# A change to a kernel

A Trainium2 kernel in raw Bass. Each change is traced through the code before it is run; then its result is given, and at the end why.

## The inputs

From the reference program:

~~~python
kernel_name = 'mk_adj_preln_d2_adj_r2_7977ea'
_drawn_inputs = setup_inputs
def setup_inputs(seed: int=0):
    np.random.seed(seed)
    _w = jnp.asarray
    def _rec_inputs():
        import jax
        import jax.numpy as jnp
        _gk = jax.random.key(seed)
        x = -0.0005207 + 1.001 * jax.random.normal(jax.random.fold_in(_gk, 1), (8192, 128), jnp.float32)
        _a = jax.random.bernoulli(jax.random.fold_in(_gk, 2), 0.000976562, (8192, 8192))
        adj = _a.astype(jnp.int32)
        return (x, adj)
    x, adj = _rec_inputs()
    def _L0_gnn_setup():
        import jax, jax.numpy as jnp
        import numpy as np
        N, D, H = (4096, 128, 128)
        KEEP_RATIO = 0.5
        TEMP = 1.0
        COS_EPS = 0.0001
        NEG = -9000000000000000.0
        def _cos_normalize(x):
            n = jnp.linalg.norm(x, axis=-1, keepdims=True)
            return x / jnp.maximum(n, COS_EPS)
        key = jax.random.key(seed)
        k1, k2, k3, k4 = jax.random.split(key, 4)
        features = jax.random.normal(k1, (N, D), dtype=jnp.float32)
        adj = jax.random.randint(k2, (N, N), 0, 2, dtype=jnp.int32)
        Wq = jax.random.normal(k3, (H, D), dtype=jnp.float32) * 0.001
        Wk = jax.random.normal(k4, (H, D), dtype=jnp.float32) * 0.001
        return {'features': features, 'adj': adj, 'Wq': Wq, 'Wk': Wk}
    _L0_gnn_all = _L0_gnn_setup()
    _L0_gnn_in = {k: v for k, v in _L0_gnn_all.items() if k in ('Wq', 'Wk')}
    del _L0_gnn_all
    def _L1_gnn_setup():
        import jax, jax.numpy as jnp
        import numpy as np
        N = 4096
        D_IN = 128
        D_OUT = 128
        NEG_INF = -9000000000000000.0
        key = jax.random.key(seed)
        k1, k2, k3, k4 = jax.random.split(key, 4)
        node_features = jax.random.normal(k1, (N, D_IN), dtype=jnp.float32)
        adjacency_matrix = jax.random.randint(k2, (N, N), 0, 2, dtype=jnp.int32)
        W = jax.random.normal(k3, (D_OUT, D_IN), dtype=jnp.float32) / np.sqrt(D_IN)
        b_W = jnp.zeros((D_OUT,), dtype=jnp.float32)
        a_vec = jax.random.normal(k4, (2 * D_OUT,), dtype=jnp.float32) / np.sqrt(2 * D_OUT)
        b_a = jnp.zeros((1,), dtype=jnp.float32)
        return {'node_features': node_features, 'adjacency_matrix': adjacency_matrix, 'W': W, 'b_W': b_W, 'a_vec': a_vec, 'b_a': b_a}
    _L1_gnn_all = _L1_gnn_setup()
    _L1_gnn_in = {k: v for k, v in _L1_gnn_all.items() if k in ('W', 'b_W', 'a_vec', 'b_a')}
    del _L1_gnn_all
    return {'x': x, 'adj': adj, 'L0_gnn_Wq': _L0_gnn_in['Wq'], 'L0_gnn_Wk': _L0_gnn_in['Wk'], 'L1_gnn_W': _L1_gnn_in['W'], 'L1_gnn_b_W': _L1_gnn_in['b_W'], 'L1_gnn_a_vec': _L1_gnn_in['a_vec'], 'L1_gnn_b_a': _L1_gnn_in['b_a']}
def setup_inputs(seed=0):
    import zlib
    import numpy as np
    out = dict(_drawn_inputs(seed))
    spreads = {'L1_gnn_b_W': (0.0, 0.1)}
    factors = {}
    for name, (base, spread) in spreads.items():
        noise = np.random.default_rng([zlib.crc32(name.encode()), seed]).standard_normal(out[name].shape)
        drawn = base * np.exp(spread * noise) if base else spread * noise
        out[name] = jnp.asarray(drawn.astype(out[name].dtype))
    for name, factor in factors.items():
        out[name] = (out[name] * factor).astype(out[name].dtype)
    return out
~~~

## The kernel

This version passes the check below. Parts that the changes do not touch are left out, as marked.

~~~python
import concourse.bass as bass
from concourse import mybir
from contextlib import ExitStack
class Chain:
    def __init__(self, eng, sem):
        self.eng, self.sem, self.at, self.n = eng, sem, 0, 0
    def __call__(self, instruction):
        self.n += 1
        instruction.then_inc(self.sem, 1)
        self.eng.wait_ge(self.sem, self.at + self.n)
    def add(self, instruction):
        self.n += 1
        instruction.then_inc(self.sem, 1)
        return self.n
    def wait(self, n):
        self.eng.wait_ge(self.sem, self.at + n)
    def loop(self, i, first, per):
        self.start, self.first, self.per = self.at + self.n, first, per
        self.at, self.n = self.start + (i - first) * per, 0
    def ended(self, end):
        assert self.n == self.per, (self.n, self.per)
        self.at, self.n = self.start + (end - self.first) * self.per, 0
def peel(eng, link, first, end, body):
    before = link.n if link else 0
# ... lines 25 to 32 left out
def adjacency_layers(nc, x, adj, wq, wk, w, b_w, a_vec, b_a, out):
    fp32, fp16, bf16, i32, fp8 = mybir.dt.float32, mybir.dt.float16, mybir.dt.bfloat16, mybir.dt.int32, mybir.dt.float8e4
    ALU, ACT, AX = mybir.AluOpType, mybir.ActivationFunctionType, mybir.AxisListType
    N, D = x.shape
    P = 128
# ... lines 38 to 49 left out
    S, K = 24, 5
    QT, C = 8, 27
    NQ = T // QT
    SPAN = ((0, 4), (2, 8), (5, 11), (8, 14), (12, 18), (15, 21), (18, 24), (21, 27))
    GIVEN = (range(0, 4), range(4, 8), range(8, 11), range(11, 14), range(14, 18), range(18, 21), range(21, 24), range(24, 27))
    SETS = ((range(0, 2), range(2, 4)), (range(4, 6), range(6, 8)), (range(8, 11),), (range(11, 14),),
            (range(14, 16), range(16, 18)), (range(18, 21),), (range(21, 24),), (range(24, 27),))
    MOST, WIDE = 4, 6 * P
# ... lines 58 to 62 left out
    ROW = D + 2
    CODE, ID, OFF, REC = D, D + S, D + S + 1, D + S + 2
    EPS, COS_EPS, LEAK, KEEP = 1e-5, 1e-4, 0.2, 0.5
# ... lines 66 to 73 left out
    tab0 = nc.dram_tensor("tab0", (N + 1, ROW), fp32).ap()
    tab1 = nc.dram_tensor("tab1", (N + 1, ROW), fp32).ap()
# ... lines 76 to 87 left out
    ctx = ExitStack()
    with ctx:
        def sb(name, shape, dt=fp32):
            return ctx.enter_context(nc.sbuf_tensor(name, shape, dt))
        def sem(name):
            return ctx.enter_context(nc.semaphore(name))
# ... lines 94 to 99 left out
        column, checks = sb("column", [P, 1]), sb("checks", [P, 3 + 2 * QT])
# ... lines 101 to 105 left out
        wa = sb("wa", [P, ROW])
# ... lines 107 to 117 left out
        A_W = RING * PIECE + T * REC + (GR * K + CR) * ROW + CR * REC
# ... lines 119 to 127 left out
        G = [take(K * ROW).rearrange("p (s c) -> p s c", s=K) for _ in range(GR)]
        Gc = take(CR * ROW).rearrange("p (s c) -> p s c", s=CR)
        Ec = take(CR * REC).rearrange("p (s c) -> p s c", s=CR)
        ring_i = [r.bitcast(i32) for r in ring]
        ring8 = [r.bitcast(fp8).rearrange("p (n b) -> p n b", b=4)[:, :, 0] for r in ring]
        pos[0] = g_at
        hst = [take(TB * ROW).rearrange("p (s c) -> p s c", s=TB) for _ in range(HR)]
        hT = [take(TB * D).rearrange("p (s c) -> p s c", s=TB) for _ in range(2)]
        assert pos[0] <= g_at + (GR * K + CR) * ROW
        prod = [sb(f"prod{p}", [P, SLOTS, D]) for p in range(2)]
        qksq = [prod[p][:, 0:2 * TB, :] for p in range(2)]
        wraw = prod[0][:, 0:3, :].rearrange("p s c -> p (s c)")
        diag = [sb(f"diag{p}", [P, K, D]) for p in range(DR)]
        brow = prod[0][0:1, 3:5, :].rearrange("p s c -> p (s c)")[:, 0:D + 1]
        Wc = sb("Wc", [P, 9, P])
        W = [[Wc[:, c, :] for c in range(6)],
             [*(Wc[:, c, :] for c in range(6, 9)), *(proj[:, c * D:(c + 1) * D] for c in range(3))]]
        meanb = Wc[:, 0, :]
        R = [sb(f"R{p}", [P, WIDE]) for p in range(2)]
        score = [sb(f"score{p}", [P, SLOTS]) for p in range(2)]
        weight = [sb(f"weight{p}", [P, SLOTS]) for p in range(4)]
        h2, hT2, tw = sb("h2", [P, 2, D]), sb("hT2", [P, 2 * D]), sb("tw", [P, 2, ROW])
        bst, mv = sb("bst", [P, TB, 6]), [sb(f"mv{p}", [P, TB, 2]) for p in range(8)]
        mv2 = [sb(f"mv2{p}", [P, 2, 2]) for p in range(2)]
        lnv, root0, newton, eps = sb("lnv", [P, 2]), sb("root0", [P, 2]), sb("newton", [P, 2]), sb("eps", [P, 1])
        eps_kept = sb("eps_kept", [P, 1])
        deviation, norm = [sb(f"deviation{p}", [P, TB]) for p in range(4)], [sb(f"norm{p}", [P, 2 * TB]) for p in range(2)]
        norm2, rnorm = [sb(f"norm2{p}", [P, 2 * TB]) for p in range(2)], [sb(f"rnorm{p}", [P, 2 * TB]) for p in range(4)]
        den = [sb(f"den{p}", [P, 1]) for p in range(2)]
        top = sb("top", [P, 2, 2, TOP])
        keys = sb("keys", [P, 2, HALF])
        edge_row = R[0][0:1, 0:2 * ROW].rearrange("p (a c) -> p a c", a=2)
        FLAT = 4 * TOP
        keyi, wi = sb("keyi", [P, FLAT], i32), sb("wi", [P, FLAT], i32)
        wpos = sb("wpos", [P, 2, 2 * TOP])
        left = [sb(f"left{r}", [P, FLAT])[:, :] for r in range(ROUNDS)]
        tbit = [sb(f"tbit{r}", [P, FLAT], i32) for r in range(ROUNDS - 1)]
        expo = [sb(f"expo{r}", [P, 2, 2 * TOP], i32) for r in range(ROUNDS - 1)]
        expo.append(keyi[:, :].rearrange("p (a s) -> p a s", a=2))
        cand = sb("cand", [P, 2, ROUNDS, 2 * TOP])
# ... lines 168 to 174 stand in the diff
        def spread(a, n):
            return a.unsqueeze(2).to_broadcast([P, a.shape[1], n])
        def repeat(a, n):
            return a.unsqueeze(1).to_broadcast([P, n, a.shape[1]])
        s_w, s_const, s_cpool, s_cdve = sem("weights_loaded"), sem("constants_made"), sem("pool_chain"), sem("const_chain")
        s_wt, s_edge, s_edged = sem("weights_multiplied"), sem("edge_rows_stored"), sem("edge_rows_made")
        s_asum, s_wcopied = sem("avec_summed"), sem("weights_copied")
        s_x = [sem(f"x_loaded_{b}") for b in range(8)]
        s_adj = [sem(f"adj_loaded_{r}") for r in range(RING)]
        s_piece = sem("piece_folded")
        def load_piece(sp, m):
            t, f = m // PIECES, m % PIECES
            sp.dma_start(ring_i[m % RING], adj_b[t // TB, t % TB, :, f * PIECE:(f + 1) * PIECE]).then_inc(s_adj[m % RING], 16)
        def loads_sync(sp):
            def load_x(b):
                sp.dma_start(res[:, 8 * b:8 * b + 8, :].rearrange("p (b s) c -> p b s c", s=TB),
                             x_b[:, 2 * b:2 * b + 2, :, :]).then_inc(s_x[b], 16)
            load_x(0)
            for k, m in enumerate((wq, wk, w)):
                sp.dma_start(wraw[:, k * D:(k + 1) * D], m).then_inc(s_w, 16)
            sp.dma_start(avec[:, 0:1], a_vec[D:2 * D].rearrange("(p o) -> p o", o=1)).then_inc(s_w, 16)
            sp.dma_start(avec[:, 1:2], a_vec[0:D].rearrange("(p o) -> p o", o=1)).then_inc(s_w, 16)
            sp.dma_start(bcol[:, :], b_w.rearrange("(p o) -> p o", o=1)).then_inc(s_w, 16)
            sp.dma_start(brow[:, 0:D], b_w.rearrange("(o p) -> o p", o=1)).then_inc(s_w, 16)
            sp.dma_start(brow[:, D:D + 1], b_a.rearrange("(o p) -> o p", o=1)).then_inc(s_w, 16)
            for b in range(1, 4):
                load_x(b)
            for m in range(RING):
                load_piece(sp, m)
            for b in range(4, 8):
                load_x(b)
            sp.wait_ge(s_edged, 1)
            for p, tab in enumerate((tab0, tab1)):
                sp.dma_start(tab[0:1, :], edge_row[:, p, :]).then_inc(s_edge, 16)
        def constants_gpsimd(pool):
            link = Chain(pool, s_cpool)
            link(nc.gpsimd.memset(ident[:, :], 0.0))
            nc.gpsimd.affine_select(out=ident[:, :], in_=ident[:, :], compare_op=ALU.not_equal,
                                    fill=1.0, base=0, pattern=[[-1, P]], channel_multiplier=1).then_inc(s_const, 1)
            nc.gpsimd.memset(column[:, :], 1.0).then_inc(s_const, 1)
# ... lines 215 to 233 left out
        def weights_tensor(pe):
            pe.wait_ge(s_const, 2)
            pe.wait_ge(s_w, 128)
            nc.tensor.transpose(ps[3][:, 0:D], wraw[:, 0:D], ident[:, :])
            nc.tensor.transpose(ps[3][:, D:2 * D], wraw[:, D:2 * D], ident[:, :])
            nc.tensor.matmul(ps[3][:, 2 * D:3 * D], wraw[:, D:2 * D], wraw[:, 0:D], start=True, stop=True).then_inc(s_wt, 1)
            nc.tensor.transpose(ps[7][:, 0:D], wraw[:, 2 * D:3 * D], ident[:, :])
            nc.tensor.matmul(ps[7][:, D:D + 2], wraw[:, 2 * D:3 * D], avec[:, :], start=True, stop=True)
            nc.tensor.matmul(ps[7][:, 2 * D:3 * D], column[0:1, 0:1].to_broadcast([1, P]), brow[0:1, 0:D], start=True, stop=True)
            pe.wait_ge(s_asum, 1)
            nc.tensor.matmul(ps[7][:, 3 * D:3 * D + 1], bcol[:, 0:1].to_broadcast([P, P]), asum[:, :], start=True, stop=False)
            nc.tensor.matmul(ps[7][:, 3 * D:3 * D + 1], column[0:1, 0:1].to_broadcast([1, P]), brow[0:1, D:D + 1], start=False,
                             stop=True).then_inc(s_wt, 1)
        def constants_vector(dve, link):
# ... lines 248 to 260 left out
            for b in range(BITS):
                nc.vector.tensor_scalar(fold[:, b, :], ident[:, :], float(1 << (POS + b + ONE8)), None,
                                        ALU.mult).then_inc(s_cdve, 1)
        MADE = 2 + HR + 2 + QT + BITS
        def weights_vector(dve):
# ... lines 266 to 268 left out
            nc.vector.tensor_scalar(proj[:, 0:2 * D], ps[3][:, 0:2 * D], 1.0 / KEEP, None, ALU.mult).then_inc(s_wcopied, 1)
            nc.vector.tensor_scalar(proj[:, 2 * D:3 * D], ps[3][:, 2 * D:3 * D], KEEP ** -2, None,
                                    ALU.mult).then_inc(s_wcopied, 1)
            dve.wait_ge(s_wt, 2)
            nc.vector.tensor_copy(wa[:, :], ps[7][:, 0:ROW]).then_inc(s_wcopied, 1)
            nc.vector.tensor_copy(bias[:, :], ps[7][:, 2 * D:3 * D]).then_inc(s_wcopied, 1)
            nc.vector.tensor_copy(c0[:, :], ps[7][:, 3 * D:3 * D + 1]).then_inc(s_wcopied, 1)
        COPIED = 5
        class Second:
# ... lines 278 to 298 left out
            def vector_stats(self, dve, link, i):
                dve.wait_ge(self.root, 2 * i + 2)
                link(nc.vector.tensor_tensor(newton[:, :], root0[:, :], root0[:, :], ALU.mult))
                link(nc.vector.scalar_tensor_tensor(out=newton[:, :], in0=mv2[i % 2][:, :, 1], scalar=EPS, in1=newton[:, :],
                                                    op0=ALU.add, op1=ALU.mult))
                link(nc.vector.tensor_scalar(newton[:, :], newton[:, :], -0.5, 1.5, ALU.mult, ALU.add))
                two = slice(2 * i, 2 * i + 2)
                link(nc.vector.tensor_tensor(rstd_all[:, two], newton[:, :], root0[:, :], ALU.mult))
                nc.vector.scalar_tensor_tensor(out=nb_all[:, two], in0=mv2[i % 2][:, :, 0], scalar=-1.0, in1=rstd_all[:, two],
                                               op0=ALU.mult, op1=ALU.mult).then_inc(self.stats, 1)
# ... lines 309 to 330 left out
            def tensor_pr(self, pe, i):
                pe.wait_ge(self.hT, i + 1)
                for p in range(2):
                    last = nc.tensor.matmul(second_ps[:, p * 256:p * 256 + ROW], hT2[:, p * D:(p + 1) * D], wa[:, :],
                                            start=True, stop=True)
                last.then_inc(self.pr, 1)
            def scalar_rows(self, act, i):
                act.wait_ge(self.pr, i + 1)
                if i >= 1:
                    act.wait_ge(self.stored, 16 * i)
                got_ps = second_ps.rearrange("p (s c) -> p s c", s=2)
                nc.scalar.activation(tw[:, :, 0:D + 1], got_ps[:, :, 0:D + 1], ACT.Copy).then_inc(self.rows, 1)
                nc.scalar.activation(s1_all[:, 2 * i:2 * i + 2], got_ps[:, :, D + 1], ACT.Identity,
                                     bias=c0[:, :]).then_inc(self.rows, 1)
                act.wait_ge(self.rows, 2 * i + 2)
                act.dma_start(self.rows_at(tab1, 2 * i, 2), tw[:, :, :]).then_inc(self.stored, 16)
            def all_stored(self, eng):
                eng.wait_ge(self.stored, 16 * PAIRS)
        s_var, s_dev, s_n2, s_nrm = sem("t0_variances"), sem("t0_deviations"), sem("t0_norms2"), sem("t0_norms")
        s_ln, s_h, s_tr, s_hT = sem("t0_stats"), sem("t0_h"), sem("t0_transposed"), sem("t0_hT")
        s_qk, s_k, s_sq, s_rows, s_kp = sem("t0_qk"), sem("t0_k"), sem("t0_squares"), sem("t0_rows"), sem("t0_keys")
        s_tst, s_kc, s_res0 = [sem(f"t0_stored_{p}") for p in range(HR)], sem("t0_keys_copied"), sem("t0_residuals")
        s_free, s_n, s_off = sem("keys_free"), sem("spill_counts"), sem("spill_offsets")
        s_took = sem("spill_offsets_taken")
        s_R, s_E, s_Eev, s_idx = sem("owner_mask"), sem("owner_rows"), sem("owner_rows_copied"), sem("shared_idx_written")
        s_own, s_last = sem("own_idx_written"), sem("last_own_gathered")
        s_g = [[sem(f"{tag}_gathered_{q}") for q in range(GR)] for tag in ("own", "spill")]
        s_prod, s_red, s_ex = sem("l0_products"), sem("l0_scores"), sem("l0_weights")
        s_dg, s_W, s_pv, s_fin = sem("l0_diag"), sem("l0_spill_weights"), sem("l0_weighted"), sem("l0_finished")
        s_ch0, s_flagT, s_flag, s_miss = sem("l0_chain"), sem("flag_transposed"), sem("flag_set"), sem("flag_columns")
        second = Second("second", block_rows_of)
        pos[0] = 0
        R1 = [take(WIDE) for _ in range(4)]
        mask = [take(WIDE // 2).bitcast(bf16) for _ in range(MASKS1)]
        sc = [take(K + WIDE) for _ in range(2)]
        WT = [take(WIDE).rearrange("p (s c) -> p s c", c=P) for _ in range(2)]
        outb = [take(D) for _ in range(4)]
        assert pos[0] <= RING * PIECE
        pos[0] = g_at
        GO = [take(K * ROW).rearrange("p (s c) -> p s c", s=K) for _ in range(GR1)]
        GS = take(CR1 * ROW).rearrange("p (s c) -> p s c", s=CR1)
        rest = [h2[:, p, :] for p in range(2)]
# ... lines 373 to 381 stand in the diff
        s_go = [*s_g[0], *s_g[1][0:GR1 - GR]]
        go_before = [16 * K * len(range(q, T, GR)) for q in range(GR)]
        go_before[(T - 1) % GR] -= 16 * (K - 3)
        go_before += [16 * sum(len(GIVEN[t % QT]) for t in range(q, T, GR)) for q in range(GR)]
        s_gs = [sem(f"l1_spill_gathered_{u}") for u in range(QT)]
        s_T, s_sc, s_ex1, s_tr1 = sem("l1_edge_scores"), sem("l1_scores"), sem("l1_exp"), sem("l1_weights_transposed")
        s_WT, s_dg1, s_pv1, s_rows1 = sem("l1_spill_weights"), sem("l1_diag"), sem("l1_weighted"), sem("l1_rows")
        s_out = [sem(f"l1_stored_{q}") for q in range(4)]
        def span(t):
            first, end = SPAN[t % QT]
            return first, end - first
        def runs(t):
            g, n = C * (t // QT) + GIVEN[t % QT][0], len(GIVEN[t % QT])
            a = min(n, CR - g % CR)
            return [(0, a, g % CR)] + ([(a, n, 0)] if a < n else [])
        def shared(t, c):
            v = t if c in GIVEN[t % QT] else t - 1
            return v, K + c - GIVEN[v % QT][0], (C * (t // QT) + c) % CR
        def paired(t):
            return sum(PAIRED) * (t // QT) + sum(PAIRED[0:t % QT])
        def sets(t):
            return sum(map(len, SETS)) * (t // QT) + sum(map(len, SETS[0:t % QT]))
        def made(t):
            return 2 * t + sum(len(runs(v)) for v in range(t))
        def red(t):
            return K * t + C * (t // QT) + GIVEN[t % QT][0]
        def spilled(t):
            return 16 * sum(len(GIVEN[v % QT]) for v in range(t % GR, t + 1, GR))
# ... lines 410 to 416 stand in the diff
            e, n = (C * (t // QT) + GIVEN[t % QT][0]) % CR1, len(GIVEN[t % QT])
            a = min(n, CR1 - e)
            return [(0, a, e)] + ([(a, n, 0)] if a < n else [])
        def spreads(t):
            return sum(len(on_ring(v)) for v in range(t))
        def masks1_scalar(act, t):
            first, n = span(t)
            r, m = R1[t % 4][:, 0:n * P], mask[t % MASKS1][:, 0:n * P]
            if t >= MASKS1:
                act.wait_ge(s_taken, taken(t - MASKS1 + 1))
            nc.scalar.activation(r, iota[:, 0:n * P], ACT.Abs, bias=middle[:, t:t + 1]).then_inc(s_R1, 1)
            act.wait_ge(s_R1, 2 * t + 1)
            nc.scalar.activation(m, r, ACT.Relu, bias=reach[:, t:t + 1], scale=OUT).then_inc(s_R1, 1)
        def lists_sync(sp):
            for t in range(T):
                sp.wait_ge(s_rows1, t + 1)
                sp.dma_start(out_b[t // TB, t % TB], outb[t % 4]).then_inc(s_out[t % 4], 16)
            for q in range(4):
                sp.wait_ge(s_out[q], 16 * (T // 4))
        def lists_gpsimd(pool):
            second.all_stored(pool)
            for t in range(T):
                (h, u), q = divmod(t, QT), t % GR1
                if t >= GR1:
                    pool.wait_ge(s_pv1, t - GR1 + 1)
                for c in GIVEN[u]:
                    pool.indirect_dma_start(
                        out=GS[:, (C * h + c) % CR1, :], out_offset=None, in_=tab1,
                        in_offset=bass.IndirectOffsetOnAxis(ap=idx_shared[:, h, c:c + 1], axis=0),
                        bounds_check=None).then_inc(s_gs[u], 16)
                for s in range(K):
                    pool.indirect_dma_start(
                        out=GO[q][:, s, :], out_offset=None, in_=tab1,
                        in_offset=bass.IndirectOffsetOnAxis(ap=idx_own[:, t, s:s + 1], axis=0),
                        bounds_check=None).then_inc(s_go[q], 16)
        def lists_tensor(pe):
            pe.wait_ge(s_hm, 1)
            nc.tensor.matmul(mean_ps[:, 0:D], hmean[:, 0:1].to_broadcast([P, P]), wa[:, 0:D], start=True,
# ... lines 455 to 464 stand in the diff
                p, (first, n) = t % 2, span(t)
                pe.wait_ge(s_ex1, t + 1)
                if t >= 1:
                    pe.wait_ge(s_WT, 2 * t)
                for c in range(n):
                    last = nc.tensor.transpose(WT_ps[c // 4][:, c % 4 * P:(c % 4 + 1) * P],
                                               sc[p][:, K + c * P:K + (c + 1) * P], ident[:, :])
                last.then_inc(s_tr1, 1)
            def weighted(t):
                p, q, h, (first, n) = t % 2, t % GR1, t // QT, span(t)
                pe.wait_ge(s_dg1, t + 1)
                pe.wait_ge(s_WT, 2 * t + 2)
                if t >= 2:
                    pe.wait_ge(s_rows1, t - 1)
                for s in range(K + n):
                    lhs = diag[p][:, s, :] if s < K else WT[p][:, s - K, :]
                    rhs = GO[q][:, s, :] if s < K else GS[:, (C * h + first + s - K) % CR1, :]
                    last = nc.tensor.matmul(out_ps[p][:, 0:ROW], lhs, rhs, start=s == 0, stop=s == K + n - 1)
                last.then_inc(s_pv1, 1)
            edge_scores(0)
            edge_scores(1)
            for t in range(T):
                transposes(t)
                if t + 2 < T:
                    edge_scores(t + 2)
                weighted(t)
        def lists_scalar(act):
            def copy_weights(t):
                p, (first, n) = t % 2, span(t)
                act.wait_ge(s_tr1, t + 1)
                if t >= 2:
                    act.wait_ge(s_pv1, t - 1)
                for b in range(2):
                    m = min(n - 4 * b, 4)
                    if m > 0:
                        last = nc.scalar.copy(WT[p][:, 4 * b:4 * b + m, :],
                                              WT_ps[b][:, 0:m * P].rearrange("p (s c) -> p s c", s=m))
                        last.then_inc(s_WT, 1 if n > 4 else 2)
            def own_weights(t):
                p, (first, n) = t % 2, span(t)
                act.wait_ge(s_sc, t + 1)
                nc.scalar.activation(sc[p][:, 0:K + n * P], sc[p][:, 0:K + n * P], ACT.Exp,
# ... lines 507 to 510 left out
                for s in range(K):
                    last = nc.scalar.activation(diag[p][:, s, :], ident[:, :], ACT.Copy, scale=sc[p][:, s:s + 1])
                last.then_inc(s_dg1, 1)
# ... lines 514 to 516 left out
                if t >= 1:
                    copy_weights(t - 1)
                if t < T:
                    own_weights(t)
                if t + AT1 < T:
                    masks1_scalar(act, t + AT1)
        def lists_vector(dve):
            link = Chain(dve, s_ch1)
            def spread_scores(t):
                h, u = divmod(t, QT)
                dve.wait_ge(s_gs[u], 16 * len(GIVEN[u]) * (h + 1))
                for a, b, e in on_ring(t):
                    nc.vector.tensor_tensor(on_diag[t % 2][:, a:b, :], repeat(ident[:, :], b - a),
                                            spread(GS[:, e:e + b - a, D], P), ALU.mult).then_inc(s_spread, 1)
            def finish(t):
                p = t % 2
                link(nc.vector.scalar_tensor_tensor(out=rest[p], in0=meanb[:, :], scalar=none_all[:, t:t + 1],
                                                    in1=res[:, t, :], op0=ALU.mult, op1=ALU.add))
                link.add(nc.vector.tensor_tensor(rest[p], rest[p], bias[:, :], ALU.add))
                dve.wait_ge(s_pv1, t + 1)
                d = share[:, p:p + 1]
                link(nc.vector.tensor_scalar(d, out_ps[p][:, ONE:ONE + 1], none_all[:, t:t + 1], None, ALU.add))
                link(nc.vector.reciprocal(d, d))
                link(nc.vector.tensor_tensor(d, d, some_all[:, t:t + 1], ALU.mult))
                if t >= 4:
                    dve.wait_ge(s_out[t % 4], 16 * (t // 4))
                nc.vector.scalar_tensor_tensor(out=outb[t % 4], in0=out_ps[p][:, 0:D], scalar=d, in1=rest[p],
                                               op0=ALU.mult, op1=ALU.add).then_inc(s_rows1, 1)
            dve.wait_ge(second.hT, PAIRS)
            nc.vector.tensor_reduce(hmean[:, :], hsum[:, :], AX.X, ALU.add).then_inc(s_hm, 1)
            dve.wait_ge(s_mean, 1)
            link(nc.vector.tensor_scalar(meanb[:, :], mean_ps[:, 0:D], 1.0 / N, None, ALU.mult))
            spread_scores(0)
            spread_scores(1)
            for t in range(T):
                p, q, (first, n) = t % 2, t % GR1, span(t)
                s1 = s1_all[:, t:t + 1]
# ... lines 554 to 572 stand in the diff
                if t >= 2:
                    finish(t - 2)
                if t + 2 < T:
                    spread_scores(t + 2)
            finish(T - 2)
            finish(T - 1)
        pos[0] = 0
        wide = take(N)
        e_d = take(N)
        adj_d = e_d.bitcast(i32)
        e_t = e_d.rearrange("p (t c) -> p t c", t=T)
        feat = take(T * ROW).rearrange("p (t c) -> p t c", t=T)
        e_c, pT = [take(512) for _ in range(2)], [take(512) for _ in range(2)]
        kT, own_d, out_d = take(D), take(D), take(D)
        CH = N // 512
        NL = 8
        class Dense:
            def __init__(self, tag, over):
                self.over = over
                self.feat, self.row = sem(f"{tag}_feat"), sem(f"{tag}_row")
                self.wide_ps, self.wide, self.adj = sem(f"{tag}_wide_ps"), sem(f"{tag}_wide"), sem(f"{tag}_adj")
                if over:
                    self.stored = sem(f"{tag}_stored")
                else:
                    self.x, self.own, self.kept = sem(f"{tag}_x"), sem(f"{tag}_own"), sem(f"{tag}_keys_kept")
                    self.k_ps, self.kT = sem(f"{tag}_k_ps"), sem(f"{tag}_kT")
                self.scores, self.exp, self.masked = sem(f"{tag}_scores"), sem(f"{tag}_exp"), sem(f"{tag}_masked")
                self.blocks, self.blocks_sb, self.summed = sem(f"{tag}_blocks"), sem(f"{tag}_blocks_sb"), sem(f"{tag}_summed")
                self.rows, self.chain = sem(f"{tag}_rows"), sem(f"{tag}_chain")
            def sync(self, sp):
                tab = tab1 if self.over else tab0
                if not self.over:
                    for b in range(NB):
                        sp.dma_start(kp_tab[b * TB * P:(b + 1) * TB * P, :].rearrange("(p s) c -> p s c", s=TB),
                                     owner[:, b * TB:(b + 1) * TB, 0:D]).then_inc(self.kept, 16)
                    sp.wait_ge(self.kept, 16 * NB)
                    for b in range(NL):
                        sp.dma_start(res[:, b * 8:(b + 1) * 8, :], x_t[:, b * 8:(b + 1) * 8, :]).then_inc(self.x, 16)
# ... lines 611 to 617 left out
                def tile(t, first):
# ... lines 619 to 624 left out
                    else:
                        sp.dma_start(own_d, kp_t[bass.ds(t, 1)].rearrange("o p c -> (o p) c")).then_inc(self.own, 16)
# ... lines 627 to 630 left out
            def tensor(self, pe):
                pe.wait_ge(self.row, 16 if self.over else NL)
                for c in range(CH):
                    if c >= 2:
                        pe.wait_ge(self.wide, c - 1)
                    if self.over:
                        last = nc.tensor.matmul(ps[c % 2], column[0:1, 0:1].to_broadcast([1, P]), e_d[0:1, c * 512:(c + 1) * 512], start=True, stop=True)
                    else:
                        for s in range(4):
                            last = nc.tensor.transpose(ps[c % 2][:, s * P:(s + 1) * P], e_t[:, 4 * c + s, :], ident[:, :])
# ... lines 641 to 643 left out
                def tile(t, first):
                    if not self.over:
                        pe.wait_ge(self.own, 16 * (t + 1))
                        nc.tensor.transpose(ps[7][:, 0:P], own_d, ident[:, :]).then_inc(self.k_ps, 1)
                        pe.wait_ge(self.kT, t + 1)
                        for c in range(CH):
                            if not first or c >= 4:
                                pe.wait_ge(self.exp, CH * t + c - 3)
                            nc.tensor.matmul(ps[c % 4], kT, wide[:, c * 512:(c + 1) * 512], start=True,
# ... lines 653 to 655 left out
                    def add_up(c):
                        pe.wait_ge(self.blocks_sb, CH * t + c + 1)
                        for s in range(4):
                            last = nc.tensor.matmul(ps[6][:, 0:D], pT[c % 2][:, s * P:(s + 1) * P], feat[:, 4 * c + s, 0:D],
                                                    start=c == 0 and s == 0, stop=c == CH - 1 and s == 3)
                        last.then_inc(self.summed, 1)
                    for c in range(CH):
                        pe.wait_ge(self.masked, t + 1 if self.over else CH * t + c + 1)
                        for s in range(4):
                            a = c * 512 + s * P
                            last = nc.tensor.transpose(ps[4 + c % 2][:, s * P:(s + 1) * P], e_d[:, a:a + P], ident[:, :])
# ... lines 667 to 672 left out
            def scalar(self, act):
                def tile(t, first):
# ... lines 675 to 677 left out
                    else:
                        for c in range(CH):
# ... lines 680 to 682 left out
                            nc.scalar.activation(e_c[c % 2], ps[c % 4], ACT.Exp).then_inc(self.exp, 1)
                    for c in range(CH):
# ... lines 685 to 687 left out
                        nc.scalar.copy(pT[c % 2], ps[4 + c % 2]).then_inc(self.blocks_sb, 1)
                peel(act, None, 0, T, tile)
                act.wait_ge(self.rows, T)
            def vector(self, dve):
                link = Chain(dve, self.chain)
                if not self.over:
                    dve.wait_ge(self.feat, 16 * NL)
                    for b in range(NL):
                        eight = slice(8 * b, 8 * b + 8)
                        nc.vector.tensor_tensor(e_t[:, eight, :], feat[:, eight, 0:D], spread(feat[:, eight, RN], D),
                                                ALU.mult).then_inc(self.row, 1)
                for c in range(CH):
                    dve.wait_ge(self.wide_ps, c + 1)
                    nc.vector.tensor_copy(wide[:, c * 512:(c + 1) * 512], ps[c % 2]).then_inc(self.wide, 1)
# ... lines 702 to 707 left out
                def first_layer(t, first):
                    dve.wait_ge(self.k_ps, t + 1)
                    nc.vector.tensor_copy(kT, ps[7][:, 0:P]).then_inc(self.kT, 1)
                    dve.wait_ge(self.adj, 16 * (t + 1))
                    for c in range(CH):
                        cols = slice(c * 512, (c + 1) * 512)
                        dve.wait_ge(self.exp, CH * t + c + 1)
                        nc.vector.tensor_tensor(e_d[:, cols], e_c[c % 2], adj_d[:, cols], ALU.mult).then_inc(self.masked, 1)
# ... lines 716 to 720 left out
                    link(nc.vector.tensor_scalar(keep, none, (1.0 - KEEP) / KEEP, 1.0, ALU.mult, ALU.add))
                    link(nc.vector.scalar_tensor_tensor(out=row(res, t), in0=row(feat, t), scalar=keep, in1=row(res, t),
                                                        op0=ALU.mult, op1=ALU.add))
                    dve.wait_ge(self.summed, CH * t + CH)
                    nc.vector.scalar_tensor_tensor(out=row(res, t), in0=ps[6][:, 0:D], scalar=den_d, in1=row(res, t),
                                                   op0=ALU.mult, op1=ALU.add).then_inc(self.rows, 1)
                def second_layer(t, first):
                    s1 = s1_all[:, bass.ds(t, 1)]
                    dve.wait_ge(self.adj, 16 * (t + 1))
                    link(nc.vector.tensor_scalar(e_d, adj_d, -1.0, DENSE_FAR, ALU.add, ALU.mult))
                    link(nc.vector.tensor_tensor(e_d, e_d, wide, ALU.add))
                    link(nc.vector.tensor_scalar(e_d, e_d, s1, None, ALU.add))
                    link(nc.vector.scalar_tensor_tensor(out=e_d, in0=e_d, scalar=LEAK, in1=e_d, op0=ALU.mult, op1=ALU.max))
                    link(nc.vector.tensor_reduce(top_s, e_d, AX.X, ALU.max))
                    nc.vector.tensor_scalar(far, top_s, -1.0, None, ALU.mult).then_inc(self.scores, 1)
# ... lines 736 to 741 left out
                    nc.vector.scalar_tensor_tensor(out=out_d, in0=ps[6][:, 0:D], scalar=den_d, in1=row(res, t),
                                                   op0=ALU.mult, op1=ALU.add).then_inc(self.rows, 1)
# ... lines 744 to 796 left out
        assert all(t <= 2 * i - 2 for at in (placed, placed_soon) for t, i in at.items())
        with nc.Block() as block:
# ... lines 799 to 807 left out
            def _(pool):
                def residuals(b):
# ... lines 810 to 813 left out
                    nc.gpsimd.tensor_tensor(owner[:, four, 0:D], owner[:, four, 0:D], spread(rk, D), ALU.mult).then_inc(s_kp, 1)
# ... lines 815 to 829 left out
                def gather_shared(t):
                    pool.wait_ge(s_idx, t + 1)
                    for c in GIVEN[t % QT]:
# ... lines 833 to 847 left out
            def _(pe):
                def transposes(b):
# ... lines 850 to 852 left out
                    for s in range(TB):
                        last = nc.tensor.transpose(ps[2 + 4 * (b % 2)][:, s * D:(s + 1) * D], hst[b % HR][:, s, 0:D],
                                                   ident[:, :])
                    last.then_inc(s_tr, 1)
                def project(b):
# ... lines 858 to 860 left out
                    for f in range(2):
                        if b >= 1:
                            pe.wait_ge(s_sq, 2 * (b - 1) + f + 1)
                        for s in range(2):
                            last = nc.tensor.matmul(ps[4 + f][:, s * 256:(s + 1) * 256], hT[b % 2][:, 2 * f + s, :],
# ... lines 866 to 869 left out
                    for s in range(TB):
                        last = nc.tensor.matmul(ps[3 + 4 * (b % 2)][:, s * D:(s + 1) * D], hT[b % 2][:, s, :],
# ... lines 872 to 886 left out
                def offsets(to, i):
# ... lines 888 to 890 left out
                    nc.tensor.matmul(to, column[:, 0:1].to_broadcast([P, P]), spilled_to[:, q, u:u + 2],
                                     start=False, stop=True).then_inc(s_off, 1)
                def owners(t):
# ... lines 894 to 896 left out
                    for g, chunks in enumerate(SETS[t % QT], sets(t)):
                        if g >= 2:
                            pe.wait_ge(s_Eev, g - 1)
                        for k, c in enumerate(chunks):
                            of = [w for w in (t, t + 1) if w <= v and c in range(*SPAN[w % QT])]
                            for w in of:
                                at = c - SPAN[w % QT][0]
                                last = nc.tensor.matmul(E_ps[g % 2][:, k * REC:(k + 1) * REC], R[w % 2][:, at * P:(at + 1) * P],
                                                        owner[:, w, :], start=w == of[0], stop=w == of[-1])
                        last.then_inc(s_E, 1)
                def weighted(t):
# ... lines 908 to 912 left out
                    for j in range(n):
                        v, s, e = shared(t, SPAN[t % QT][0] + j)
                        nc.tensor.matmul(pv_ps[p][:, 0:ROW], W[p][j], Gc[:, e, :], start=j == 0, stop=False)
                    for s in range(K):
                        last = nc.tensor.matmul(pv_ps[p][:, 0:ROW], diag[t % DR][:, s, :], G[q][:, s, :], start=False,
                                                stop=s == K - 1)
                    last.then_inc(s_pv, 1)
                def weighted_last(t):
# ... lines 921 to 923 left out
                    for j in range(n):
                        v, s, e = shared(t, SPAN[t % QT][0] + j)
                        nc.tensor.matmul(pv_ps[p][:, 0:ROW], W[p][j], Gc[:, e, :], start=j == 0, stop=False)
                    for part, (a, b) in enumerate(((0, 3), (3, K))):
                        pe.wait_ge(s_dg, t + 1 + part)
                        for s in range(a, b):
                            last = nc.tensor.matmul(pv_ps[p][:, 0:ROW], diag[t % DR][:, s, :], G[q][:, s, :], start=False,
# ... lines 931 to 989 left out
            def _(act):
# ... lines 991 to 1000 left out
                def copy_hT(b):
# ... lines 1002 to 1004 left out
                    nc.scalar.copy(hT[b % 2], ps[2 + 4 * (b % 2)].rearrange("p (s c) -> p s c", s=TB)).then_inc(s_hT, 1)
                def squares(b):
                    for f in range(2):
# ... lines 1008 to 1010 left out
                        nc.scalar.activation(qksq[b % 2][:, 4 * f:4 * f + 4, :],
                                             ps[4 + f].rearrange("p (s c) -> p s c", s=4), ACT.Square).then_inc(s_sq, 1)
                def copy_keys(b):
                    act.wait_ge(s_k, b + 1)
                    nc.scalar.copy(owner[:, TB * b:TB * b + TB, 0:D],
                                   ps[3 + 4 * (b % 2)].rearrange("p (s c) -> p s c", s=TB)).then_inc(s_kc, 1)
# ... lines 1017 to 1030 left out
                def copy_owners(t):
                    if t >= GR:
                        act.wait_ge(s_W, paired(t - GR + 1))
                    for g, chunks in enumerate(SETS[t % QT], sets(t)):
# ... lines 1035 to 1042 left out
                def scores(t, first, end):
                    p, q = t % 2, t % GR
                    for s in range(first, end):
                        if s in (0, 3):
                            act.wait_ge(s_prod, made(t) + 1 + s // 3)
                        if s >= K:
                            for k, (a, b, e) in enumerate(runs(t)):
# ... lines 1050 to 1058 left out
                def slots(t):
                    return K + len(GIVEN[t % QT])
# ... lines 1061 to 1130 left out
                def last_scores(t, first, end, n):
                    act.wait_ge(s_prod, made(t) + n)
                    for s in range(first, end):
                        if s < K:
                            norm_of = G[t % GR][:, s, RN:RN + 1]
                        else:
                            norm_of = Gc[:, shared(t, GIVEN[t % QT][s - K])[2], RN:RN + 1]
# ... lines 1138 to 1179 left out
            def _(dve):
# ... lines 1181 to 1193 left out
                def stats(b):
# ... lines 1195 to 1197 left out
                    nc.vector.scalar_tensor_tensor(out=nb_all[:, four], in0=mv[b % 8][:, :, 0], scalar=-1.0,
                                                   in1=rstd_all[:, four], op0=ALU.mult, op1=ALU.mult).then_inc(s_ln, 1)
# ... lines 1200 to 1229 left out
                def decode(i):
# ... lines 1231 to 1238 left out
                    for r in range(ROUNDS):
# ... lines 1240 to 1250 left out
                        link.add(nc.vector.scalar_tensor_tensor(out=cand[:, :, r, :], in0=expo[r][:, :, :],
                                                                scalar=float(WORDS), in1=wpos[:, :, :],
                                                                op0=ALU.mult, op1=ALU.add))
# ... lines 1254 to 1257 left out
                def compact(i):
# ... lines 1259 to 1274 left out
                    link(nc.vector.scalar_tensor_tensor(out=own_fix[:, :], in0=owner[:, two, CODE], scalar=0.0,
                                                        in1=own_code[:, two], op0=ALU.is_le, op1=ALU.mult))
# ... lines 1277 to 1289 left out
                    link.add(nc.vector.tensor_scalar(reach[:, two], of, -0.5 * OUT, 0.5 * OUT, ALU.mult, ALU.add))
                    link.add(nc.vector.scalar_tensor_tensor(out=middle[:, two], in0=of, scalar=-0.5, in1=shift[:, u:u + 2],
                                                            op0=ALU.mult, op1=ALU.add))
# ... lines 1293 to 1297 left out
                def select(t):
                    h = t // QT
                    dve.wait_ge(s_Eev, sets(t + 1))
                    for a, b, e in runs(t):
                        c, f = GIVEN[t % QT][0] + a, e + b - a
                        link.add(nc.vector.tensor_tensor(sel[:, a:b], edge_at[:, c:c + b - a], Ec[:, e:f, OFF], ALU.subtract))
                    n = len(GIVEN[t % QT])
                    link.wait(link.n)
                    link(nc.vector.tensor_tensor(hit[:, 0:n, :], repeat(slot_at[:, :], n), spread(sel[:, 0:n], S), ALU.is_equal))
                    for a, b, e in runs(t):
                        link.add(nc.vector.tensor_tensor(hit[:, a:b, :], hit[:, a:b, :], Ec[:, e:e + b - a, CODE:CODE + S],
                                                         ALU.mult))
                    link.wait(link.n)
                    c = GIVEN[t % QT][0]
                    nc.vector.tensor_reduce(idx_shared[:, h, c:c + n], hit[:, 0:n, :], AX.X, ALU.max).then_inc(s_idx, 1)
                def own_products(t):
# ... lines 1314 to 1320 left out
                    for a, b in ((0, 3), (3, K)):
                        nc.vector.tensor_tensor(prod[p][:, a:b, :], G[q][:, a:b, 0:D], repeat(owner[:, t, 0:D], b - a),
                                                ALU.mult).then_inc(s_prod, 1)
                def spill_products(t):
                    p, q = t % 2, t % GR
                    dve.wait_ge(s_g[1][q], spilled(t))
                    for a, b, e in runs(t):
                        nc.vector.tensor_tensor(prod[p][:, K + a:K + b, :], Gc[:, e:e + b - a, 0:D], Ec[:, e:e + b - a, 0:D],
                                                ALU.mult).then_inc(s_prod, 1)
                def spill_weights(t):
# ... lines 1331 to 1334 left out
                    for j in range(PAIRED[t % QT]):
                        v, s, e = shared(t, SPAN[t % QT][0] + j)
                        nc.vector.tensor_scalar(W[p][j], iota[:, p * P:(p + 1) * P], Ec[:, e, ID:ID + 1],
                                                weight[v % 4][:, s:s + 1], ALU.is_equal, ALU.mult).then_inc(s_W, 1)
                def finish(t):
# ... lines 1340 to 1342 left out
                    nc.vector.scalar_tensor_tensor(out=res[:, t, :], in0=pv_ps[p][:, 0:D], scalar=den[p][:, :],
                                                   in1=res[:, t, :], op0=ALU.mult, op1=ALU.add).then_inc(s_fin, 1)
# ... lines 1345 to 1375 left out
                for t in range(-1, T):
# ... lines 1377 to 1388 left out
                    for at in (placed, placed_soon):
                        if t in at:
                            offsets(off_ps[:, 0:2], at[t])
# ... lines 1392 to 1404 left out
                    if t == T - 2:
# ... lines 1406 to 1420 left out
                        for c, bound in enumerate((float(HALF) - 1, 0.0, 0.0)):
# ... lines 1422 to 1425 left out
                def last_own_products(t, first, end, landed, n):
                    dve.wait_ge(landed, n)
                    nc.vector.tensor_tensor(prod[t % 2][:, first:end, :], G[t % GR][:, first:end, 0:D],
                                            repeat(owner[:, t, 0:D], end - first), ALU.mult).then_inc(s_prod, 1)
# ... lines 1430 to 1450 left out
def kernel(**inputs):
# ... lines 1452 to 1461 left out
    for i, (shape, dtype) in enumerate(_OUTS):
# ... lines 1463 to 1467 left out
~~~

## The check

Each version is built for the chip and then run in the instruction-level simulator with its race detector on. The run must end, and the outputs must be finite and agree with the reference within bounds. A version can fail by a data race, a semaphore race, a deadlock, NaN or inf, wrong values, a read of memory that it has not written, or a refusal by the build. The simulator fills memory that was never written with NaN and refuses most reads of bytes that still belong to an earlier tile. The race detector takes semaphore waits and drains, with what follows from them, as order. Queue order serves between TensorE's matmuls and transposes, except in the row-tile case below; on another engine it does not order a compute instruction's write after an earlier compute instruction's read, whatever the distance. It also counts as data races, when nothing orders them, two engines on one PSUM bank and 32-partition quadrant, reads included; two matmuls from different row tiles of one tiling mode into one bank and quadrant; and two Pool instructions in which different Q7 cores both read or both write the same 16 partitions, the cores being counted from each operand's start partition. A wait on an engine's compute instruction covers its earlier compute instructions. Most reads of SBUF or PSUM bytes last written under another tensor's name are refused, padding included.

## Change 1, to the kernel above

~~~diff
--- before.py
+++ after.py
@@ -168,7 +168,9 @@
         got = sb("got", [P, 2, S])
         own_fix = sb("own_fix", [P, 2])
         sel, hit = sb("sel", [P, MOST]), sb("hit", [P, MOST, S])
-        ps = [ctx.enter_context(nc.psum_tensor(f"ps{i}", [P, 512], fp32))[:, :] for i in range(8)]
+        ps = [ctx.enter_context(nc.psum_tensor(f"ps{i}", [P, 512], fp32))[:, :] for i in range(6)]
+        ps_wide = ctx.enter_context(nc.psum_tensor("ps_wide", [P, 1024], fp32))[:, :]
+        ps += [ps_wide[:, 0:512], ps_wide[:, 512:1024]]
         keys_ps = ps[0:2]
         pv_ps, E_ps, second_ps, off_ps = ps[2:4], ps[4:6], ps[6], ps[7]
         off0_ps = ps[2]
@@ -373,9 +375,10 @@
         ends = cand[:, :, :, :].rearrange("p a r s -> p (a r s)")[:, 0:T].rearrange("p (q u) -> p q u", u=QT)
         assert pos[0] - g_at <= (GR * K + CR) * ROW + CR * REC
         negm, share = sb("negm", [P, 2]), sb("share", [P, 2])
-        T_ps, WT_ps, out_ps = (ps[0], ps[1], ps[6], ps[7]), ps[2:4], ps[4:6]
+        T_ps, WT_ps, raw_ps = (ps[0], ps[1], ps[5]), ps[2:4], ps_wide
+        out_ps = [ps[4][:, 0:ROW], ps[4][:, ROW:2 * ROW]]
         on_diag = [prod[p][:, 0:MOST, :] for p in range(2)]
-        mean_ps = ps[5]
+        mean_ps = ps[4][:, 2 * ROW:2 * ROW + D]
         s_taken, s_spread = sem("l1_edge_scores_taken"), sem("l1_edge_scores_on_diagonals")
         s_hm, s_mean, s_ch1 = sem("mean_h"), sem("mean_row"), sem("l1_chain")
         s_R1 = sem("l1_owner_mask")
@@ -410,7 +413,7 @@
         def window(t):
             (first, n), g = span(t), GIVEN[t % QT]
             tail = g[0] - first
-            return ([(0, tail, (t - 1) % 4, first - GIVEN[(t - 1) % QT][0])] if tail else []) + [(tail, n, t % 4, 0)]
+            return ([(0, tail, (t - 1) % 3, first - GIVEN[(t - 1) % QT][0])] if tail else []) + [(tail, n, t % 3, 0)]
         def taken(t):
             return sum(len(window(v)) for v in range(t))
         def on_ring(t):
@@ -455,10 +458,10 @@
                              stop=True).then_inc(s_mean, 1)
             def edge_scores(t):
                 n = len(GIVEN[t % QT])
-                if t >= 4:
-                    pe.wait_ge(s_taken, taken(t - 2))
+                if t >= 3:
+                    pe.wait_ge(s_taken, taken(t - 1))
                 pe.wait_ge(s_spread, spreads(t + 1))
-                last = nc.tensor.matmul(T_ps[t % 4][:, 0:n * P], column[:, 0:1].to_broadcast([P, P]),
+                last = nc.tensor.matmul(T_ps[t % 3][:, 0:n * P], column[:, 0:1].to_broadcast([P, P]),
                                         on_diag[t % 2][:, 0:n, :], start=True, stop=True)
                 last.then_inc(s_T, 1)
             def transposes(t):
@@ -554,19 +557,19 @@
                 m = mask[t % MASKS1]
                 dve.wait_ge(s_T, t + 1)
                 dve.wait_ge(s_R1, 2 * t + 2)
-                if t >= 2:
-                    dve.wait_ge(s_tr1, t - 1)
-                    dve.wait_ge(s_dg1, t - 1)
                 link.wait(link.n)
                 for a, b, bank, at in window(t):
-                    nc.vector.scalar_tensor_tensor(out=sc[p][:, K + a * P:K + b * P], in0=T_ps[bank][:, at * P:(at + b - a) * P],
+                    nc.vector.scalar_tensor_tensor(out=raw_ps[:, K + a * P:K + b * P], in0=T_ps[bank][:, at * P:(at + b - a) * P],
                                                    scalar=s1, in1=m[:, a * P:b * P], op0=ALU.add,
                                                    op1=ALU.subtract).then_inc(s_taken, 1)
                 dve.wait_ge(s_taken, taken(t + 1))
                 dve.wait_ge(s_go[q], go_before[q] + 16 * K * (t // GR1 + 1))
-                link(nc.vector.tensor_scalar(sc[p][:, 0:K], GO[q][:, 0:K, D], s1, None, ALU.add))
-                whole = sc[p][:, 0:K + n * P]
-                link(nc.vector.scalar_tensor_tensor(out=whole, in0=whole, scalar=LEAK, in1=whole, op0=ALU.mult,
+                link(nc.vector.tensor_scalar(raw_ps[:, 0:K], GO[q][:, 0:K, D], s1, None, ALU.add))
+                raw, whole = raw_ps[:, 0:K + n * P], sc[p][:, 0:K + n * P]
+                if t >= 2:
+                    dve.wait_ge(s_tr1, t - 1)
+                    dve.wait_ge(s_dg1, t - 1)
+                link(nc.vector.scalar_tensor_tensor(out=whole, in0=raw, scalar=LEAK, in1=raw, op0=ALU.mult,
                                                     op1=ALU.max))
                 link(nc.vector.tensor_reduce(negm[:, p:p + 1], whole, AX.X, ALU.max))
                 nc.vector.tensor_scalar(negm[:, p:p + 1], negm[:, p:p + 1], -1.0, None, ALU.mult).then_inc(s_sc, 1)
~~~

### Trace

1. The diff, hunk by hunk.
 - Allocation: `ps` becomes six [P, 512] tensors plus `ps_wide` [P, 1024], with `ps[6]` and `ps[7]` as its halves.
 - Layer 1 names: `T_ps` goes from four banks to three (0, 1, 5). `WT_ps` stays on 2 and 3. `raw_ps` is `ps_wide` (6, 7). Both `out_ps` entries and `mean_ps` move into bank 4.
 - `window`: bank index modulo 3.
 - `edge_scores`: `s_taken` wait from `t >= 3` at `taken(t - 1)`, destination `T_ps[t % 3]`.
 - Vector loop: raw scores are written to `raw_ps`, the leaky step reads it twice and writes `sc[p]`, and the `s_tr1` and `s_dg1` waits stand later.

2. Does PSUM still fit? Six tensors take 6 x 2 KiB per partition and `ps_wide` takes 4 KiB, which makes 16 KiB, all eight banks. Each matmul into `ps[6]` or `ps[7]` stays in a 512-column half, hence in one bank. The slices have unit inner step, so `second_ps.rearrange(...)` still forms a legal pattern. This closes.

3. Is the three-bank ring safe? `window(t)` reads bank t % 3 and, with a tail, bank (t - 1) % 3. `edge_scores(3)` overwrites bank 0, last read by `window(1)`; it waits for `taken(2)`, the windows of tiles 0 and 1. `edge_scores(4)` overwrites bank 1, last read by `window(2)`; it waits `taken(3)`, which covers windows 0 to 2. A middle trip, t = 30: bank 0 held tile 27, last read by `window(28)`, and `taken(29)` covers it. The last trip T - 1 has the same distance. While tile t's matmul writes its bank, windows t - 1 and t - 2 touch only the other two. The ring closes.

4. Can the stronger wait deadlock? The tensor engine issues `transposes(t)` and then `edge_scores(t + 2)`, which waits `taken(t + 1)`. Those increments precede the vector engine's `s_sc` for tile t, and `transposes(t)` already needed `s_ex1` of that tile. The wait adds no cycle.

5. Are `raw_ps` bytes written before they are read? For n = 4 the windows write columns 5 to 516 and the own scores write 0 to 4, so `raw_ps[:, 0:K + n * P]` is full. For n = 6 the width is 773, within 1024. The write of one window may cross column 512; it is a VectorE write of fp32, and the Trainium skill's PSUM page asks for a 4-byte dtype there. The wait on `s_taken` and the `link` on the own scores precede the leaky step. The next trip's writes follow a chained wait on that step. Earlier ScalarE reads of `ps[6]` precede the second layer's gathers: `spread_scores(0)` waits on them, they follow `second.all_stored(pool)`, and that store followed the `rows` wait. This closes.

6. Is the moved `s_tr1` / `s_dg1` wait still before the overwrite of `sc[p]`? Nothing writes `sc[p]` before the leaky step now, and both waits stand directly in front of it. The transposes and diagonal builds of tile t - 2 are therefore finished. This closes.

7. Is the leaky step legal? It has `in0=raw` and `in1=raw`, two tensor inputs in PSUM. The removed form read `whole` from SBUF on both sides. The Trainium skill's PSUM page says that a VectorE instruction may take at most one tensor input from PSUM, and that a second one is read as zeros with no error. On the chip the step would give max(0.2 x, 0): x = 2 gives 0.4 instead of 2, and x = -1 gives 0 instead of -0.2. These are wrong scores. Whether the builder refuses the operand is not shown, so a refusal remains possible.

8. `mean_ps` in bank 4: the mean matmul writes columns 260 to 387, and the vector engine copies them after `s_mean`. `weighted(0)`, the next writer of bank 4, needs `s_dg1` at 1, which needs `s_sc` at 1, which the vector engine reaches after the linked copy. The mean closes.

9. The two outputs in bank 4: columns 0 to 129 belong to even tiles and 130 to 259 to odd tiles. All 128 partitions are used, so each access touches every quadrant. Can `weighted(t)` run while `finish(t - 1)` reads? The tensor engine has
 `if t >= 2: pe.wait_ge(s_rows1, t - 1)`,
 which covers `finish(0)` to `finish(t - 2)`. The vector engine has `dve.wait_ge(s_pv1, t + 1)` in `finish(t)`, so `finish(t - 1)` waits only for `weighted(t - 1)`.

10. First trips. `weighted(1)` has no `s_rows1` wait; it needs `s_dg1` at 2 and `s_WT` at 4. `finish(0)` runs in vector trip 2 and waits `s_pv1` at 1. Once `weighted(0)` is done, `finish(0)` may read columns 129 and 0 to 127 while `weighted(1)` writes 130 to 259 of the same bank. Before the change these were banks 4 and 5.

11. Does something indirect order them? A middle trip, `weighted(30)` against `finish(29)` in vector trip 31: the trip's waits reach `edge_scores(31)`, `transposes(29)`, `s_dg1` of tile 29, masks, and gathers. The newest gather is tile 32's from `spread_scores(32)`, which waits for `s_pv1` at 33 - `GR1`. It would cover `weighted(30)` only with `GR1` equal to 2, and that constant is on an omitted line.

12. The last pair settles it without `GR1`. `finish(T - 2)` follows the loop and waits `s_pv1` at T - 1. The newest gather is tile T - 1's, which waits `s_pv1` at T - `GR1`, no later than `weighted(T - 2)` for any ring of two or more. `weighted(T - 1)` waits `s_rows1` at T - 2, ending at `finish(T - 3)`. Its other waits, `s_dg1` at T and `s_WT` at 2T, come from `s_sc` of trip T - 1, before `finish(T - 2)`. No edge runs either way between this pair. The skill's PSUM page calls a TensorE write against a VectorE read in one bank and quadrant a collision even at disjoint columns.

13. Weighing. The unordered bank 4 pair is present on every schedule and the race detector counts it. The doubled PSUM input corrupts values, which a final comparison would meet later. A build refusal over that operand would come first, but no printed line or message establishes one. The forecast is a data race on bank 4 between `weighted` and the previous tile's `finish`.

Verdict before the run: it fails with a data race (chance of passing: 2 in 100).

### Result

The version was refused by the build.

~~~text
AssertionError: scalar_tensor_tensor: in0 and in1 cannot both be in PSUM; an instruction reads at most one non-scalar input from PSUM (copy one to SBUF first)
  line 1182, in adjacency_layers: @block.vector
  line 1451, in _: either(dve, rows_vector, lists_vector)
  line 785, in either: lists(eng)
  line 572, in lists_vector: link(nc.vector.scalar_tensor_tensor(out=whole, in0=raw, scalar=LEAK, in1=raw, op0=ALU.mult,
~~~

## Trying a fix

Step 7 found this: the refused `in0` and `in1` on line 572 are both `raw`, in PSUM. The leak product must pass through `sc[p]`. Steps 9 to 12 also found `finish(t - 1)` unordered against `weighted(t)` in bank 4; `weighted(t)` must wait for `s_rows1` at t.

~~~diff
--- before.py
+++ after.py
@@ -478,6 +478,6 @@
                 pe.wait_ge(s_dg1, t + 1)
                 pe.wait_ge(s_WT, 2 * t + 2)
-                if t >= 2:
-                    pe.wait_ge(s_rows1, t - 1)
+                if t >= 1:
+                    pe.wait_ge(s_rows1, t)
                 for s in range(K + n):
                     lhs = diag[p][:, s, :] if s < K else WT[p][:, s - K, :]
@@ -570,5 +570,6 @@
                     dve.wait_ge(s_tr1, t - 1)
                     dve.wait_ge(s_dg1, t - 1)
-                link(nc.vector.scalar_tensor_tensor(out=whole, in0=raw, scalar=LEAK, in1=raw, op0=ALU.mult,
+                link(nc.vector.tensor_scalar(whole, raw, LEAK, None, ALU.mult))
+                link(nc.vector.scalar_tensor_tensor(out=whole, in0=raw, scalar=1.0, in1=whole, op0=ALU.mult,
                                                     op1=ALU.max))
                 link(nc.vector.tensor_reduce(negm[:, p:p + 1], whole, AX.X, ALU.max))
~~~

Each leaky instruction now reads one PSUM tensor, and max(x, 0.2 x) is unchanged. Both follow the waits that free `sc[p]`. Bank 4 alternates strictly between `weighted` and `finish`. The stronger wait risks a deadlock, but `finish(t - 1)` needs only `weighted(t - 1)`, `edge_scores(t + 1)` and gathers already required before `edge_scores(t + 2)`. The remaining risk is bank-crossing access or an omitted user of banks 5 to 7. Chance of passing: 87 in 100.

The patched version passed the check.

The run confirms that the two-step leaky form builds and passes, though not on a chip. It tests neither hunk alone, so the bank 4 race and the need for the new wait rest on steps 9 to 12, not on a run. The patch gives up the overlap of `weighted(t)` with `finish(t - 1)`. "`finish(t - 1)` needs only" is too narrow: `s_R1`, `s_tr1`, `s_dg1` and `s_out` are also awaited. "Must pass through `sc[p]`" is too strong: other SBUF space would serve.

## Why change 1 failed

The deciding rule is the limit of one non-scalar PSUM input, from the message and the PSUM page cited in step 7. Before the change `whole` was a slice of `sc[p]` in SBUF, so naming it twice was legal. The builder asserts while it emits `lists_vector`, so neither schedule nor data plays a part. The window instruction earlier in the trip was accepted with `T_ps[bank]` in PSUM and `m` in SBUF.

On a chip. The build refuses this version, so no program exists and nothing reaches a chip.

The trace in hindsight. Step 7 quoted the right operands and the right rule, but left open whether the builder enforces it. Step 13 then set the refusal aside because "no printed line or message establishes one", and ranked a race above it. A race needs a built program. `in0=raw`, `in1=raw` and `raw_ps = ps_wide` are fixed in the text, and the check lists a refusal by the build among its failures, so a plain breach of an operand rule deserved the first rank.

Step 3 also says that windows t - 1 and t - 2 touch only the other two banks. That is false when `window(t - 2)` has a tail, since it reads bank (t - 3) % 3, the bank being written; `window(1)` reads bank 0. The ring closes through `pe.wait_ge(s_taken, taken(t - 1))`, which covers that window.

The bank 4 overlap of steps 9 to 12 was never run, since the build stopped first. The patched version orders each such pair through `s_rows1`, so its pass agrees with the trace but does not show that the detector would have reported the overlap.

To carry over. When a change moves a VectorE intermediate from SBUF to PSUM, check every VectorE instruction that reads it for a second tensor input in PSUM, the same tensor named twice included. Rank such a fixed operand breach, which the builder can assert on, above any race.
